# A change to a kernel

A Trainium2 kernel in raw Bass. Each change is traced through the code before it is run; then its result is given, and at the end why.

## The inputs

From the reference program:

~~~python
kernel_name = 'mk_conv_preact_d2_conv_nchw192_r2_d7508c'
~~~

The reference program's inputs, by name, type and shape:

~~~text
x: float32 [8, 96, 48, 48]
L0_conv_in_proj_w: float32 [384, 96]
L0_conv_conv_w: float32 [192, 1, 3, 3]
L0_conv_conv_b: float32 [192]
L0_conv_x_proj_w: float32 [4, 44, 192]
L0_conv_dt_w: float32 [4, 192, 12]
L0_conv_dt_b: float32 [4, 192]
L0_conv_A_logs: float32 [768, 16]
L0_conv_Ds: float32 [768]
L0_conv_ln_w: float32 [192]
L0_conv_ln_b: float32 [192]
L0_conv_out_proj_w: float32 [96, 192]
L1_conv_w_qkv: float32 [288, 96]
L1_conv_w_dw: float32 [288, 1, 3, 3]
L1_conv_w_proj: float32 [96, 96]
~~~

## The kernel

This version passes the check below. Parts that the changes do not touch are left out, as marked.

~~~python
from contextlib import ExitStack
import numpy as np
import concourse.bass as bass
from concourse import mybir
F32 = mybir.dt.float32
BF16 = mybir.dt.bfloat16
ALU = mybir.AluOpType
ACT = mybir.ActivationFunctionType
C, H, W = 96, 48, 48
L = H * W
HL = L // 2
DI, DA, DB = 192, 128, 64
K, N, R = 4, 16, 12
PC = 384
NPC = L // PC
# ... lines 16 to 19 left out
SPG = TG * SPT
DSTEPS = NG * SPG
BODY = 2 * SPG
NS = NG // 2
# ... lines 24 to 27 left out
MB = L // 128
# ... lines 29 to 46 left out
STRETCHES = K * NS
# ... lines 48 to 53 left out
COPY_O, DEN_MM, DEN_LN, DEN_EXP, DIVIDE, PROJ_MM, PROJ_EV, RESIDUAL = 1, 3, 3, 4, 5, 8, 8, 16
# ... lines 55 to 83 left out
    before = {x: order[i - ring] if i >= ring else None for i, x in enumerate(order)}
# ... lines 85 to 89 left out
        self.engine, self.sem, self.base, self.count, self.n = engine, sem, b * count, count, 0
# ... lines 91 to 94 left out
    def wait(self, n=None):
# ... lines 96 to 101 left out
def build(nc, NB, a, out):
    ctx = ExitStack()
    with ctx:
        def sb(name, shape, dt=F32):
            return ctx.enter_context(nc.sbuf_tensor(name, shape, dt))
        def sem(name):
            return ctx.enter_context(nc.semaphore(name))
# ... lines 109 to 125 left out
        group_mean = sb("group_mean", [C, C])
# ... lines 127 to 130 left out
        gn_eps = sb("gn_eps", [128, 1])
        xres = sb("xres", [C, L])
# ... lines 133 to 154 left out
        f_mv = sb("f_mv", [C, 2])
        f_gn = sb("f_gn", [C, 6])
        xs = ut_buf[0][0:C, :]
# ... lines 158 to 167 left out
        yt = [hc_buf[:, 0:L], hc_buf[:, L:2 * L]]
# ... lines 169 to 184 left out
        ps = ctx.enter_context(nc.psum_tensor("ps", [128, 8, 512], F32))
# ... lines 186 to 188 left out
        xn_dram = nc.dram_tensor("xn_scratch", [NB, C, L], F32).ap()
        u_dram = nc.dram_tensor("u_scratch", [NB, 2, DI, L], F32).ap()
        xd_dram = nc.dram_tensor("xd_scratch", [NB, 2, 128, L], F32).ap()
        part_dram = nc.dram_tensor("part_scratch", [2, NG, 3, 32, L], BF16).ap()
        delta_dram = nc.dram_tensor("delta_scratch", [2, DI, L], F32).ap()
        y_dram = nc.dram_tensor("y_scratch", [2, DI, L], F32).ap()
        qk_dram = nc.dram_tensor("qk_scratch", [2, HEADS, 3, HD, L], BF16).ap()
        names = """w_loaded const_set eps_set skip_summed xr_loaded gn_stat gn_mean gn_dev gn_var
# ... lines 197 to 203 stand in the diff
            pj_done pj_ev xo_done out_stored dve_chain""".split()
        s = {n: sem(n) for n in names}
# ... lines 206 to 217 left out
        def bank(i, p=128, n=PC):
            return ps[0:p, i, 0:n]
        def rows(c):
            hf = c // (NPC // 2)
# ... lines 222 to 234 left out
        def of_batch(dram, b):
            return dram[bass.ds(b, 1)]
# ... lines 237 to 267 left out
        def job_split(engine, kidx, q, j, name, first):
# ... lines 269 to 271 left out
            def own(stage):
                engine.wait_ge(s["job_pool"], BI * NP + place(POOL_JOBS, j, stage))
            if name == "add":
                engine.wait_ge(s["job_act"], BI * NA + place(ACT_JOBS, j, "ln"))
# ... lines 276 to 297 left out
            ins.then_inc(s["job_pool"], 1)
# ... lines 299 to 301 left out
        def chunk(kk, i):
            cc = SPT - 1 - i if KS_ORDER[kk] >= 2 else i
            return slice(cc * SC, (cc + 1) * SC)
# ... lines 305 to 307 left out
        def even_count(fb):
            if isinstance(fb, int) and fb < 2:
                return 6 * fb
            return fb * 6 + 6
        def odd_count(fb):
# ... lines 313 to 318 stand in the diff
                 (conv_bias[0], "conv_b_a"), (conv_bias[1], "conv_b_b"), (x_proj[0], "x_proj_a"),
                 (x_proj[1], "x_proj_b"), (dt_proj[0], "dt_proj_a"), (dt_proj[1], "dt_proj_b"),
# ... lines 321 to 324 left out
                 (pick_channel, "pick_channel"), (sum_states, "sum_states"), (group_mean, "group_mean"),
                 (mean192, "mean192"), (head_ones, "head_ones"), (ident, "ident"), (pick_den, "pick_den")]
        W_LOADED = 16 * len(loads)
        def apart(engine):
            engine.sem_inc(passed[engine.engine], 1)
# ... lines 330 to 346 stand in the diff
            for q in range(NS):
                with engine.Fori(0, 1):
# ... lines 349 to 351 left out
        def _(sp):
# ... lines 353 to 357 left out
            def load_delta(kidx, kk, n):
# ... lines 359 to 364 left out
                if not (isinstance(kidx, int) and kidx == 0 and n < RD):
                    sp.wait_ge(s["h_ready"], kidx * DSTEPS + n - (RD - 1))
# ... lines 367 to 383 left out
            def store_y(kk, q, j0, j1):
                for j in range(j0, j1):
                    rows8 = y_dram[kk // 2, 8 * 2 * TG * q:8 * 2 * TG * (q + 1), j * YP:(j + 1) * YP]
                    src = y_acc[8 * j:8 * j + 8, 2 * TG * YP * q:2 * TG * YP * (q + 1)]
                    sp.dma_start(rows8.rearrange("(t d) r -> d t r", d=8),
                                 src.rearrange("p (t r) -> p t r", r=YP)).then_inc(s["y_stored"], 16)
            def store_delta(kidx, kk, q, j):
# ... lines 391 to 396 left out
                else:
                    for hf in range(2):
                        sp.dma_start(delta_dram[kk % 2, DA:DI, hf * HL + q * PC:hf * HL + (q + 1) * PC],
                                     d[64 * hf:64 * hf + 64, :]).then_inc(delta_stored[0], 16)
            def store_job(kidx, kk, q, j):
                BI = kidx * NS + q
                sp.wait_ge(s["job_pool"], BI * NP + place(POOL_JOBS, j, "u2"))
# ... lines 404 to 411 left out
            def load_job(b, kidx, k, q, j):
# ... lines 413 to 415 left out
                else:
                    sp.wait_ge(s["job_pool"], BI * NP + place(POOL_JOBS, 0, "times_u"))
                    apart(sp)
                    sp.wait_ge(s["dt_mm"], BI * JOBS + 2)
# ... lines 420 to 422 left out
                if j < 2:
                    cols = piece(2 * q + j)
                    sp.dma_start(job_d[:, piece(j)], d_src[r:r + R, cols]).then_inc(job_loaded[j], 16)
                    sp.dma_start(job_u[:, piece(j)], u_src[0:DA, cols]).then_inc(job_loaded[j], 16)
                else:
                    for hf in range(2):
                        cols = slice(hf * HL + q * PC, hf * HL + (q + 1) * PC)
                        sp.dma_start(job_d[:, piece(hf)], d_src[r:r + R, cols]).then_inc(job_loaded[j], 16)
                        sp.dma_start(job_u[64 * hf:64 * hf + 64, 0:PC], u_src[DA:DI, cols])\
                          .then_inc(job_loaded[j], 16)
            def front_step(fb, f, t):
                if f == 0:
                    if t == 0:
                        at_least(sp, "f_xd", fb * 12)
                        apart(sp)
                        at_least(sp, "f_uts", fb * 48)
# ... lines 439 to 445 stand in the diff
                    c, n = f - 1, fb * CHUNKS + f - 1
# ... lines 447 to 452 left out
                    if t == 20:
# ... lines 454 to 456 left out
                        sp.dma_start(dst[0:DA, piece(c)], uc[0][:, :]).then_inc(s["f_us"], 16)
                        sp.dma_start(dst[DA:DI, piece(c)], uc[1][:, :]).then_inc(s["f_us"], 16)
# ... lines 459 to 463 left out
                else:
                    if f == CHUNKS + 1 and t == 5:
# ... lines 466 to 470 left out
                        sp.dma_start(dst[0:DA, :], ut_buf[0][:, :]).then_inc(s["f_uts"], 16)
# ... lines 472 to 474 left out
                    for i in range(3):
                        if t == 10 + 6 * i:
# ... lines 477 to 479 left out
                            sp.dma_start(of_batch(xd_dram, fb)[0, 1, :, piece(c)], xd_stage[:, :])\
                              .then_inc(s["f_xds"], 16)
            def load_chunk(fb, c):
                at_least(sp, "f_in", 2 * (fb * CHUNKS + c))
                apart(sp)
# ... lines 485 to 495 stand in the diff
                    front_step(fb, c + 1, 20)
                    front_step(fb, c + 1, 23)
                front_step(fb, CHUNKS + 1, 5)
            def store_odd(fb, c):
                sp.wait_ge(s["f_xd"], fb * 12 + 6 + c + 1)
                apart(sp)
                sp.dma_start(of_batch(xd_dram, fb)[0, 1, :, piece(c)], odd_stage[c % 3]).then_inc(f_xo[c % 3], 16)
            def front_stored(fb):
                inside = isinstance(fb, int) and fb == 1
# ... lines 505 to 524 left out
            def next_keys(ab, i, c):
                sp.wait_ge(s["s_done"], (ab * STRETCHES + i) * PIECES + (c + 1) * (PIECES // SPT))
                load_keys(1, c)
            def stretch(b, kk, q, ab, more):
# ... lines 529 to 535 left out
                if same and q == 1:
                    if kk:
                        sp.wait_ge(s["hc_ready"], kidx * DSTEPS)
                    load_rep(b, kk + 1, 0)
                for t in range(BODY):
# ... lines 541 to 586 left out
                    if t == JOB_START[1] + 12 and last and same:
                        BI = (kidx + 1) * NS + q
                        sp.wait_ge(s["ubc"], kidx * DSTEPS + q * BODY + SPG)
# ... lines 590 to 594 left out
                if not last:
                    sp.wait_ge(s["ubc"], kidx * DSTEPS + (q + 1) * BODY)
                    load_st(kk, 2 * q + 3)
                elif same:
                    sp.wait_ge(s["ubc"], (kidx + 1) * DSTEPS)
                    load_st(kk + 1, 1)
                    for c in range(1, SPT):
                        sp.wait_ge(s["hc_ready"], (kidx + 1) * DSTEPS - (SPT - c))
# ... lines 603 to 617 left out
            def first_queries_keys():
                load_queries(0)
                for c in range(SPT):
# ... lines 621 to 626 stand in the diff
                front_stored(0)
                for q in range(NS):
# ... lines 629 to 660 left out
            def before_enter(b, fb):
# ... lines 662 to 664 left out
                for n in range(LEAD):
                    if n == 3:
                        if fb is not None:
# ... lines 668 to 670 left out
                        apart(sp)
                    first_deltas(b * K, 0, n)
# ... lines 673 to 689 stand in the diff
                sp.dma_start(out[bass.ds(ab, 1), :, :].rearrange("b c l -> (b c) l"), xres[:, :])\
                  .then_inc(s["out_stored"], 16)
# ... lines 692 to 712 stand in the diff
                    sp.wait_ge(part_stored[1], ((b + 1) * K + 1) * (NS * 64))
                    apart(sp)
                    sp.wait_ge(delta_stored[0], ((b + 1) * K + 1) * (NS * 48))
                    apart(sp)
# ... lines 717 to 722 stand in the diff
                    before_enter(b + 1, fb)
            def attention(ab):
# ... lines 725 to 728 left out
                for i in range(STRETCHES):
                    if i + 1 < STRETCHES:
                        sp.wait_ge(s["s_done"], (ab * STRETCHES + i) * PIECES + 1)
# ... lines 732 to 738 left out
        def _(pool):
            def front_step(fb, f, t):
                if f == 0 and 14 <= t < 17:
                    i = t - 14
                    if i == 0:
                        pool.wait_ge(s["f_std"], (fb + 1) * 2)
                        apart(pool)
                    x = xs[:, i * SC:(i + 1) * SC]
                    pool.tensor_scalar(x, x, f_gn[:, 0:1], f_gn[:, 4:5], ALU.subtract, ALU.mult)\
                        .then_inc(s["f_norm"], 1)
                if f in (1, CHUNKS) and t == 0:
                    n = fb * CHUNKS + f - 1
                    at_least(pool, "f_in", 2 * n)
                    apart(pool)
                    lo = 0 if f == 1 else 9
                    pool.memset(xc[:, lo * W:(lo + 1) * W], 0.0).then_inc(s["f_edge"], 1)
                if 2 <= f <= CHUNKS + 1 and t in (1, 2):
                    c, n = f - 2, fb * CHUNKS + f - 2
                    if t == 1:
                        pool.wait_ge(s["f_gelu"], 2 * n + 2)
                        apart(pool)
                        if c == 0:
                            pool.wait_ge(s["f_xn"], (fb + 1) * 16)
                            apart(pool)
                        dst = ut_buf[0][:, :].rearrange("p (w h) -> p h w", h=H)[:, 8 * c:8 * c + 8, :]
                        pool.tensor_copy(dst, square(uc[0][:, :])).then_inc(s["f_ut"], 1)
                    else:
                        dst = ut_buf[1][0:64, :].rearrange("p (w h) -> p h w", h=H)[:, 8 * c:8 * c + 8, :]
# ... lines 767 to 774 stand in the diff
                if c == 3:
                    front_step(fb, CHUNKS, 0)
# ... lines 777 to 781 left out
            def leftover(f, t, n):
                if t == DIVIDE:
                    pool.wait_ge(s["den_act"], f * 2)
                    pool.tensor_tensor(att_o, att_o, att_r, ALU.mult).then_inc(s["on_ready"], 1)
                if t == RESIDUAL:
                    pool.wait_ge(s["pj_ev"], f)
                    x = xres[:, bass.ds(n * PC, PC)]
                    pool.tensor_tensor(x, x, att_p, ALU.add).then_inc(s["xo_done"], 1)
            def last_leftover(ab):
                for t in (DIVIDE, RESIDUAL):
# ... lines 792 to 798 stand in the diff
                        for t in range(BODY):
                            X = kidx * DSTEPS + q * BODY + t
                            tile, v = divmod(t, SPT)
                            if first and tile == 0:
                                pool.wait_ge(rep_loaded[1][v], 16 * (kidx + 1))
                            if v == 0 and not (first and tile < 2):
                                pool.wait_ge(s["hc_used"], kidx * (NG * TG) + q * (2 * TG) + (tile - 1))
                            pool.wait_ge(s["h_ready"], X + 1)
                            pool.tensor_tensor(hc[tile % 2][:, chunk(kk, v)], h_ring[t % 2], rep_third(1, kk, v),
                                               ALU.mult).then_inc(s["hc_ready"], 1)
                            if ab is not None and not (first and kk == 0):
                                leftover(ab * STRETCHES + kk * NS + q, t, chunk_before(kk, q, first))
                            if inside and kk * NS + q < FRONT:
                                front_step(1, kk * NS + q, t)
                            if kk + 1 < K or more:
                                for when, j, _, name in POOL_JOBS:
                                    if when == t:
                                        job_split(pool, kidx + 1, q, j, name, False)
                    stretches(pool, stretch)
                if ab is not None:
                    last_leftover(ab)
# ... lines 820 to 843 left out
        def _(act):
# ... lines 845 to 850 left out
            def group_std(b):
                act.wait_ge(s["gn_var"], b + 1)
                act.activation(gn[:, 2:3], ps[0:C, 7, 1:2], ACT.Sqrt, bias=gn_eps[0:C, :]).then_inc(s["gn_std"], 1)
            def job_stage(kidx, k, q, j, name, bk, first):
                BI = kidx * NS + q
                d, m = jobs_f[j % 2]
                bias = dt_bias[j // 2][:, k:k + 1]
                def own(stage):
                    act.wait_ge(s["job_act"], BI * NA + place(ACT_JOBS, j, stage))
                if name == "abs":
                    if j == 2:
                        act.wait_ge(s["job_pool"], BI * NP + place(POOL_JOBS, 0, "u2"))
                        act.wait_ge(delta_stored[0], BI * 48 + 16)
                    elif not first:
                        act.wait_ge(s["job_pool"], BI * NP)
                        act.wait_ge(delta_stored[j], BI * (48, 16)[j])
                    act.wait_ge(s["dt_mm"], BI * JOBS + j + 1)
                    ins = act.activation(d, bank(bk), ACT.Abs, bias=bias)
                elif name == "relu":
                    ins = act.activation(m, bank(bk), ACT.Relu, bias=bias)
# ... lines 871 to 873 left out
                else:
                    own("exp")
                    ins = act.activation(d, d, ACT.Ln, bias=1.0)
                ins.then_inc(s["job_act"], 1)
            def front_step(fb, f, t):
# ... lines 879 to 885 stand in the diff
                    act.activation(f_gn[:, 4:5], f_gn[:, 2:3], ACT.Exp, scale=-0.5).then_inc(s["f_std"], 1)
                if 1 <= f <= CHUNKS:
                    c, n = f - 1, fb * CHUNKS + f - 1
                    if t in (5, 7):
# ... lines 890 to 897 left out
                        act.copy(dst, square(ps[0:p, front_bank(fb), 0:XC])).then_inc(s["f_pad"], 1)
                    if t == 13:
# ... lines 900 to 905 left out
                        act.copy(uc[0][:, :], bank(front_bank(fb))).then_inc(s["f_pre"], 1)
# ... lines 907 to 928 left out
            def front_pads(fb, c):
                n = fb * CHUNKS + c
                for i, p in ((0, 128), (1, 64)):
# ... lines 932 to 937 left out
                    act.copy(dst, square(ps[0:p, i, 0:XC])).then_inc(s["f_pad"], 1)
            def front_part(fb, c, part):
                n = fb * CHUNKS + c
                if part == "gelu":
# ... lines 942 to 951 left out
                    act.activation(uc[1][:, :], bank(3, 64), ACT.Gelu, bias=conv_bias[1][0:64, :])\
                        .then_inc(s["f_gelu"], 1)
                    act.activation(uc[0][:, :], bank(2), ACT.Gelu, bias=conv_bias[0][:, :])\
# ... lines 955 to 958 left out
                else:
# ... lines 960 to 966 stand in the diff
                    front_part(fb, c, "out")
            def project_out(fb, i):
                act.wait_ge(s["f_xp"], fb * 12 + i + 1)
                apart(act)
                if i >= CHUNKS and not (isinstance(fb, int) and fb == 1):
                    c = i - CHUNKS
                    if not (isinstance(fb, int) and fb == 0 and c < 3):
# ... lines 974 to 979 left out
                act.copy(xd_stage[:, :], bank(front_bank(fb))).then_inc(s["f_xd"], 1)
            def stretch(b, kk, q, first, ab, more, scan=True):
# ... lines 982 to 992 left out
                for t in range(BODY):
                    if scan:
                        n = kidx * DSTEPS + q * BODY + t
                        act.wait_ge(delta_loaded[t % RD], ((kidx * NS + q) * (BODY // RD) + (t // RD + 1)) * 16)
                        apart(act)
                        act.activation(da_ring[t % RD], da_ring[t % RD], ACT.Exp,
                                       scale=a_cols[:, bass.ds(q * (2 * TG) + (k * NG * TG + t // SPT), 1)])\
                            .then_inc(s["da_ready"], 1)
# ... lines 1001 to 1004 left out
                    for p in step_scores(t, scan and att_first) if att else ():
                        m, h = divmod(p, HG)
                        if h == 0 and not (att_first and m < 2):
                            act.wait_ge(s["pv_done"], f * MB + (m - 1))
# ... lines 1009 to 1015 left out
            def leftover(f, t, den_bank, proj_bank):
                if t == DEN_LN:
                    act.wait_ge(s["den_done"], f)
                    act.activation(att_r, bank(den_bank), ACT.Ln, scale=NEAR_1).then_inc(s["den_act"], 1)
                if t == DEN_EXP:
                    act.wait_ge(s["den_act"], f * 2 - 1)
                    act.activation(att_r, att_r, ACT.Exp, scale=-1.0).then_inc(s["den_act"], 1)
# ... lines 1023 to 1046 stand in the diff
                for c in range(NPC + 1):
                    if c < NPC:
# ... lines 1049 to 1062 left out
                for c in range(NPC):
# ... lines 1064 to 1069 left out
                    act.activation(zg[c % 2][1][part, :], ps[part, j + 1, 0:PC], ACT.Gelu).then_inc(s["z_act"], 1)
# ... lines 1071 to 1082 left out
                for n in range(NORMS + 1):
# ... lines 1084 to 1088 left out
                    if n:
                        x = nrt[(n - 1) % 2]
                        act.wait_ge(s["n_max"], b * NORMS + n)
                        act.activation(x, x, ACT.Ln).then_inc(s["n_ln"], 1)
# ... lines 1093 to 1102 left out
                    act.wait_ge(s["a_r1"], b * 2 + o + 1)
                    act.copy(parts[t][1], qkv[t]).then_inc(s["a_s2"], 1)
# ... lines 1105 to 1111 stand in the diff
            dve.memset(gn_eps[:, :], GN_EPS).then_inc(s["eps_set"], 1)
            dve.wait_ge(s["w_loaded"], W_LOADED)
# ... lines 1114 to 1117 left out
            def group_norm(b, chain, x):
# ... lines 1119 to 1126 left out
                dve.scalar_tensor_tensor(out=gn[:, 3:4], in0=gn[:, 1:2], scalar=gn[:, 1:2], in1=mv[:, 1:2],
                                         op0=ALU.mult, op1=ALU.add).then_inc(s["gn_dev"], 1)
# ... lines 1129 to 1132 left out
            def front_step(fb, f, t):
                if f:
                    return
                if 3 <= t < 6:
                    if t == 3:
                        dve.wait_ge(s["f_loaded"], (fb + 1) * 16)
                        apart(dve)
                    for c in (2 * (t - 3), 2 * (t - 3) + 1):
                        dve.bn_stats(f_stats[:, 6 * c:6 * c + 6], xs[:, piece(c)]).then_inc(s["f_stat"], 1)
                if t == 6:
                    dve.wait_ge(s["f_stat"], fb * 7 + 6)
                    apart(dve)
                    dve.bn_aggr(f_mv[:, :], f_stats[:, :]).then_inc(s["f_stat"], 1)
# ... lines 1146 to 1152 stand in the diff
                       .then_inc(s["f_dev"], 1)
                    dve.wait_ge(s["f_dev"], fb * 3 + 2)
                    apart(dve)
                    dve.scalar_tensor_tensor(out=f_gn[:, 3:4], in0=f_gn[:, 1:2], scalar=f_gn[:, 1:2],
                                             in1=f_mv[:, 1:2], op0=ALU.mult, op1=ALU.add)\
                       .then_inc(s["f_dev"], 1)
# ... lines 1159 to 1174 left out
            def mult_b(kidx, kk, q, t, first):
                if first and t < SPT:
                    dve.wait_ge(rep_loaded[0][t], 16 * (kidx + 1))
                dve.wait_ge(s["ubc"], kidx * DSTEPS + q * BODY + (t + 1))
                dve.tensor_tensor(u_slot(t), u_slot(t), rep_third(0, kk, t % SPT), ALU.mult)\
                   .then_inc(s["b_ready"], 1)
            def scan_chunk(kidx, kk, q, t, first):
                X = kidx * DSTEPS + q * BODY + t
                back = KS_ORDER[kk] >= 2
                dve.wait_ge(s["da_ready"], X + 1)
                if not (first and t < 2):
                    dve.wait_ge(s["hc_ready"], X - 1)
                if not (first and t == 0):
                    dve.wait_ge(s["h_ready"], X)
                dve.wait_ge(s["b_ready"], X + 1)
# ... lines 1190 to 1196 left out
                dve.tensor_tensor_scan(o, d0, d1, init, ALU.mult, ALU.add).then_inc(s["h_ready"], 1)
            def y_evacuate(kidx, q, T, add, parts_of=None):
                if parts_of is not None:
                    dve.wait_ge(s["q_stored"], (parts_of + 1) * 48)
                dve.wait_ge(s["hc_used"], kidx * NT + q * (2 * TG) + (T + 1))
                dst = y_acc[:, bass.ds(q * (2 * TG * YP) + T * YP, YP)]
                if add:
                    dve.tensor_tensor(dst, bank(BANK_Y, n=YP), dst, ALU.add).then_inc(s["y_ev"], 1)
                else:
                    dve.tensor_copy(dst, bank(BANK_Y, n=YP)).then_inc(s["y_ev"], 1)
            def leftover(f, t):
                if t == COPY_O:
                    dve.wait_ge(s["pv_done"], f * MB)
                    dve.tensor_copy(att_o, bank(BANK_PV)).then_inc(s["o_copied"], 1)
            def stretch(b, kk, q, first, ab, more, scan=True):
# ... lines 1212 to 1214 left out
                for t in range(BODY):
                    if scan:
                        mult_b(kidx, kk, q, t, first)
                        if kk == 2 and first and t == 2 * SPT:
                            dve.wait_ge(s["y_stored"], b * (2 * NS * 256) + NS * 256)
# ... lines 1220 to 1222 left out
                    if att and not att_first:
                        leftover(ab * STRETCHES + kk * NS + q, t)
                    if scan and inside and kk * NS + q < FRONT:
# ... lines 1226 to 1257 stand in the diff
                                                   op0=ALU.mult, op1=ALU.add)
                ins.then_inc(s["y_summed"], 1)
                dve.wait_ge(s["y_summed"], b + 1)
                def both(c):
                    part, cols = rows(c)
                    return ((0, slice(0, 128), y[0][:, piece(c)]), (1, part, y[1][part, cols]))
# ... lines 1264 to 1269 left out
                dve.wait_ge(s["xr_loaded"], (b + 1) * 16)
# ... lines 1271 to 1294 left out
                for n in range(NORMS + 1):
# ... lines 1296 to 1302 left out
                    if n:
                        dve.wait_ge(s["n_rt"], b * NORMS + n)
                        x = qkv[SPLIT[(n - 1) // 2]][:, ((n - 1) % 2) * HL:((n - 1) % 2 + 1) * HL]
                        dve.tensor_tensor(x, x, nrt[(n - 1) % 2], ALU.mult).then_inc(s["n_mul"], 1)
# ... lines 1307 to 1310 left out
                def values(j):
                    m0, m1 = 4 * j, min(4 * j + 4, MB)
                    dve.wait_ge(s["v_tr"], b * 5 + j + 1)
                    src = ps[:, 5 - j, 0:(m1 - m0) * C].rearrange("p (m d) -> p m d", d=HD)
                    dve.tensor_copy(v_cols[:, m0 * HEADS:m1 * HEADS, 0:HD], src).then_inc(s["v_ev"], 1)
                for o, t in enumerate(SPLIT):
                    dve.wait_ge(s["a_s1"], b * 2 + o + 1)
                    dve.tensor_tensor(qkv[t], qkv[t], parts[t][0], ALU.subtract).then_inc(s["a_r1"], 1)
                    values(o)
                for o, t in enumerate(SPLIT):
# ... lines 1321 to 1325 left out
                    dve.tensor_tensor(parts[t][2], qkv[t], parts[t][1], ALU.subtract).then_inc(s["a_s3"], 1)
# ... lines 1327 to 1335 left out
        def _(pe):
            pe.wait_ge(s["w_loaded"], W_LOADED)
            def group_stats(b):
                pe.wait_ge(s["gn_stat"], b + 1)
                pe.matmul(ps[0:C, 7, 0:1], group_mean[:, :], mv[:, 0:1], start=True, stop=True)\
                  .then_inc(s["gn_mean"], 1)
                pe.wait_ge(s["gn_dev"], b + 1)
                pe.matmul(ps[0:C, 7, 1:2], group_mean[:, :], gn[:, 3:4], start=True, stop=True)\
                  .then_inc(s["gn_var"], 1)
                pe.wait_ge(s["xn_ready"], b + 1)
            def front_step(fb, f, t):
                if f == 0:
# ... lines 1348 to 1358 stand in the diff
                    if t == 4:
                        pe.wait_ge(s["f_chunk"], (n + 1) * 16)
                        if c in (0, CHUNKS - 1):
                            pe.wait_ge(s["f_edge"], fb * 2 + (1 if c == 0 else 2))
                        if c == 0:
                            pe.wait_ge(s["f_std"], (fb + 1) * 2)
                        else:
                            pe.wait_ge(s["f_xd"], fb * 12 + c)
                        pe.matmul(bank(front_bank(fb), n=XC), in_proj[:, 0:DA], xc[:, :], start=True, stop=True)\
                          .then_inc(s["f_in"], 1)
                    if t == 6:
                        pe.wait_ge(s["f_pad"], 2 * n + 1)
                        pe.matmul(bank(front_bank(fb), 64, XC), in_proj[:, DA:DI], xc[:, :], start=True, stop=True)\
                          .then_inc(s["f_in"], 1)
                    if 8 <= t < 13:
                        if t == 8:
                            pe.wait_ge(s["f_pad"], 2 * n + 2)
                        conv_taps(fb, 0, 2 * (t - 8))
                    if 14 <= t < 19:
                        if t == 14:
                            pe.wait_ge(s["f_pre"], n - CHUNKS + 1)
                            apart(pe)
                        conv_taps(fb, 1, 2 * (t - 14))
                    if t == 21:
                        pe.wait_ge(s["f_gelu"], 2 * n + 2)
                        pe.matmul(bank(front_bank(fb)), x_proj[0][:, 0:128], uc[0][:, :], start=True, stop=False)
                        pe.matmul(bank(front_bank(fb)), x_proj[1][0:64, 0:128], uc[1][:, :], start=False, stop=True)\
                          .then_inc(s["f_xp"], 1)
                else:
                    for i in range(3):
                        if t == 6 + 6 * i:
                            odd_projection(fb, 3 * (f - CHUNKS - 1) + i)
# ... lines 1391 to 1410 left out
            def front_chunk(fb, c):
# ... lines 1412 to 1423 left out
                if c == 0:
                    pe.wait_ge(s["f_std"], (fb + 1) * 2)
                else:
                    pe.wait_ge(s["f_xd"], fb * 12 + c)
                pe.matmul(bank(BANK_Y), x_proj[0][:, 0:128], uc[0][:, :], start=True, stop=False)
# ... lines 1429 to 1436 stand in the diff
            def conv_taps(fb, i, tap0):
                p = (128, 64)[i]
                for tap in range(tap0, min(tap0 + 2, 9)):
                    ins = pe.matmul(square(bank(front_bank(fb), p)), conv_w[i][:, tap * p:(tap + 1) * p],
# ... lines 1441 to 1446 left out
            def broadcast_u(kidx, kk, q, t, first):
                X = kidx * DSTEPS + q * BODY + t
                if not (first and t < 2):
                    pe.wait_ge(s["h_ready"], X - 1)
                src = st[t // SPG][:, chunk(kk, t % SPT)]
                pe.matmul(u_slot(t, 0, 512), pick(t), src[:, 0:512], start=True, stop=True)
                pe.matmul(u_slot(t, 512, SC), pick(t), src[:, 512:SC], start=True, stop=True).then_inc(s["ubc"], 1)
            def sum_tile(kidx, q, T, i, first=False):
                if i == 0:
                    pe.wait_ge(s["hc_ready"], kidx * DSTEPS + q * BODY + (T + 1) * SPT)
                    if not (first and T == 0):
                        pe.wait_ge(s["y_ev"], kidx * NT + q * (2 * TG) + T)
# ... lines 1459 to 1462 left out
                if i == 3:
                    ins.then_inc(s["hc_used"], 1)
            def values(hg, f, m, wait_copied):
                pe.wait_ge(s["exp_done"], f * PIECES + (m + 1) * HG)
                if wait_copied:
                    pe.wait_ge(s["o_copied"], f)
                for h in range(HG):
                    ins = pe.matmul(ps[32 * h:32 * h + 13, BANK_PV, 0:PC], v_cols[:, m * HEADS + hg * HG + h, :],
                                    probs[(m % 2) * HG + h], start=(m == 0), stop=(m == MB - 1))
                ins.then_inc(s["pv_done"], 1)
            def denominators(f, bk):
                pe.wait_ge(s["o_copied"], f)
                pe.matmul(bank(bk), pick_den[:, :], att_o, start=True, stop=True).then_inc(s["den_done"], 1)
            def project(hg, f, bk):
                pe.wait_ge(s["on_ready"], f)
                pe.matmul(bank(bk, C), proj_w[:, hg * C:(hg + 1) * C], att_o, start=True, stop=True)\
                  .then_inc(s["pj_done"], 1)
# ... lines 1480 to 1489 left out
            def stretch(b, kk, q, first, ab, more, scan=True):
# ... lines 1491 to 1541 left out
                for t in range(BODY):
# ... lines 1543 to 1563 left out
                    if att and t == 0 and prev:
                        values(prev_hg, f - 1, MB - 1, False)
                    while now and next_m * HG + HG - 1 < now[0]:
                        values(hg, f, next_m, next_m == 0 and prev)
                        next_m += 1
                    for p in now[2:]:
# ... lines 1570 to 1581 stand in the diff
                for q in range(NS):
                    for j in range(JOBS):
                        if j == 2:
                            pe.wait_ge(s["job_act"], q * NA + place(ACT_JOBS, 0, "relu"))
# ... lines 1586 to 1599 stand in the diff
                pe.wait_ge(s["y_summed"], b + 1)
                def over_channels(dst, w, x, c):
                    part, cols = rows(c)
# ... lines 1603 to 1664 left out
                for j in range(5):
                    for m in range(4 * j, min(4 * j + 4, MB)):
                        col = (m % 4) * C
                        ins = pe.transpose(ps[:, 5 - j, col:col + C], qkv[2][:, m * 128:(m + 1) * 128],
# ... lines 1669 to 1671 left out
                pe.wait_ge(s["v_ones"], b + 1)
                pe.wait_ge(s["pv_zero"], b + 1)
# ... lines 1674 to 1680 stand in the diff
    import numpy as np
    import concourse.bacc as bacc
    from concourse.bass_utils import run_bass_kernel_spmd
    x = np.asarray(inputs["x"])
    NB = x.shape[0]
    w = {n.replace("L0_conv_", "").replace("L1_conv_", "l1_"): np.asarray(v) for n, v in inputs.items()}
    def cols(m):
        return m[0:DA], np.concatenate([m[DA:DI], m[DA:DI]])
# ... lines 1689 to 1745 left out
~~~

## The check

Each version is built for the chip and then run in the instruction-level simulator with its race detector on. The run must end, and the outputs must be finite and agree with the reference within bounds. A version can fail by a data race, a semaphore race, a deadlock, NaN or inf, wrong values, a read of memory that it has not written, or a refusal by the build. The simulator fills memory that was never written with NaN and refuses most reads of bytes that still belong to an earlier tile.

## Change 1, to the kernel above

~~~diff
--- before.py
+++ after.py
@@ -197,7 +197,7 @@
             gn_std xn_ready xn_loaded pads_zero tap_mult tap_added
             f_loaded f_stat f_mean f_dev f_var f_std f_norm f_xn f_edge f_chunk f_in f_pad f_conv f_pre f_gelu
             f_ut f_ut1 f_us f_uts f_xp f_xd f_xds
-            dt_mm job_act job_pool ubc da_ready b_ready h_ready hc_ready hc_used y_ev y_stored y_loaded
+            dt_mm job_act job_pool ubc da_ready b_ready h_ready hc_ready hc_used y_ev y_stored y_loaded u_loaded
             y_summed ln_mean ln_cent ln_sq ln_var ln_log ln_rstd z_mm z_act g_ready o_mm o_ev
             qkv_mm qkv_ev qkv_zero qkv_conv n_sq n_ss n_max n_ln n_rt n_mul a_s1 a_r1 a_s2 a_s3 q_stored k_stored
             v_tr v_ev v_ones pv_zero qs_loaded s_done exp_done pv_done o_copied den_done den_act on_ready
@@ -313,6 +313,12 @@
             if isinstance(fb, int) and fb == 0:
                 return 0
             return fb * 32 - 32
+        def norms_done(fb):
+            if isinstance(fb, int) and fb < 2:
+                return 3 * fb + 1
+            return fb + 3
+        def stat_bank(fb):
+            return 1 if isinstance(fb, int) and fb == 1 else 2
         def front_bank(fb):
             return 1 if isinstance(fb, int) and fb == 1 else BANK_Y
         loads = [(in_proj, "in_projT"), (conv_w[0], "conv_w_a"), (conv_w[1], "conv_w_b"),
@@ -330,17 +336,17 @@
         def batches(engine, start, enter, directions, back, attention):
             start()
             enter(0)
-            directions(0, None, True)
+            directions(0, None, True, 2)
             back(0, 2)
             with engine.Fori(1, NB - 2) as b:
                 enter(b)
-                directions(b, b - 1, True)
+                directions(b, b - 1, True, b + 2)
                 back(b, b + 2)
             enter(NB - 2)
-            directions(NB - 2, NB - 3, True)
+            directions(NB - 2, NB - 3, True, None)
             back(NB - 2, None)
             enter(NB - 1)
-            directions(NB - 1, NB - 2, False)
+            directions(NB - 1, NB - 2, False, None)
             back(NB - 1, None)
             attention(NB - 1)
         def stretches(engine, body):
@@ -439,7 +445,7 @@
                         apart(sp)
                         sp.dma_start(xs, of_batch(a["x"], fb)[0]).then_inc(s["f_loaded"], 16)
                     if t == 19:
-                        sp.wait_ge(s["f_norm"], (fb + 1) * 3)
+                        sp.wait_ge(s["f_norm"], norms_done(fb))
                         apart(sp)
                         sp.dma_start(of_batch(xn_dram, fb)[0], xs).then_inc(s["f_xn"], 16)
                 elif f <= CHUNKS:
@@ -485,11 +491,11 @@
                 lo, hi = chunk_rows(c)
                 src = of_batch(xn_dram, fb)[0, :, (8 * c - 1 + lo) * W:(8 * c - 1 + hi) * W]
                 sp.dma_start(xc[:, lo * W:hi * W], src).then_inc(s["f_chunk"], 16)
-            def front_chunks(fb):
-                front_step(fb, 0, 19)
+            def first_chunk(fb):
                 sp.wait_ge(s["f_xn"], (fb + 1) * 16)
                 apart(sp)
                 load_chunk(fb, 0)
+            def front_chunks(fb):
                 for c in range(CHUNKS):
                     if c + 1 < CHUNKS:
                         load_chunk(fb, c + 1)
@@ -621,6 +627,8 @@
                     load_keys(0, c)
             def start():
                 front_step(0, 0, 0)
+                front_step(0, 0, 19)
+                first_chunk(0)
                 front_chunks(0)
                 for c in range(CHUNKS):
                     store_odd(0, c)
@@ -673,17 +681,17 @@
                 if fb is not None:
                     for i in (4, 5):
                         store_odd(fb, i)
-            def directions(b, ab, more):
+            def directions(b, ab, more, fb):
                 for kk in range(K):
                     kidx = b * K + kk
                     if kk + 1 == K and more:
                         front_stored(b + 1)
+                        if fb is not None:
+                            front_step(fb, 0, 0)
                     stretches(sp, lambda q, first: stretch(b, kk, q, ab, more))
                     if kk % 2:
                         sp.wait_ge(s["y_ev"], (kidx + 1) * NT)
                         store_y(kk, NS - 1, 0, 16)
-                if ab is not None:
-                    store_out(ab)
             def store_out(ab):
                 sp.wait_ge(s["xo_done"], (ab + 1) * STRETCHES)
                 apart(sp)
@@ -692,21 +700,6 @@
                 sp.wait_ge(s["out_stored"], (ab + 1) * 16)
                 apart(sp)
             def back(b, fb):
-                if fb is not None:
-                    front_step(fb, 0, 0)
-                sp.wait_ge(s["y_stored"], (b + 1) * (2 * NS * 256))
-                apart(sp)
-                sp.dma_start(y[0], y_dram[0, 0:DA, :]).then_inc(s["y_loaded"], 16)
-                sp.dma_start(yt[0], y_dram[1, 0:DA, :]).then_inc(s["y_loaded"], 16)
-                for hf in range(2):
-                    p = slice(64 * hf, 64 * hf + 64)
-                    sp.dma_start(y[1][p, :], y_dram[0, DA:DI, hf * HL:(hf + 1) * HL]).then_inc(s["y_loaded"], 16)
-                    sp.dma_start(yt[1][p, :], y_dram[1, DA:DI, :]).then_inc(s["y_loaded"], 16)
-                    sp.dma_start(u[1][p, :], of_batch(u_dram, b)[0, 0, DA:DI, hf * HL:(hf + 1) * HL])\
-                      .then_inc(s["y_loaded"], 16)
-                sp.dma_start(u[0], of_batch(u_dram, b)[0, 0, 0:DA, :]).then_inc(s["y_loaded"], 16)
-                sp.dma_start(xres[:, :], a["x"][bass.ds(b, 1), :, :].rearrange("b c l -> (b c) l"))\
-                  .then_inc(s["xr_loaded"], 16)
                 if not (isinstance(b, int) and b == NB - 1):
                     sp.wait_ge(part_stored[0], ((b + 1) * K + 1) * (NS * 128))
                     apart(sp)
@@ -717,6 +710,27 @@
                     sp.wait_ge(delta_stored[1], ((b + 1) * K + 1) * (NS * 16))
                     apart(sp)
                 sp.dma_start(xn, of_batch(xn_dram, b)[0]).then_inc(s["xn_loaded"], 16)
+                if fb is not None:
+                    front_step(fb, 0, 19)
+                sp.wait_ge(s["y_stored"], (b + 1) * (2 * NS * 256))
+                apart(sp)
+                if fb is not None:
+                    first_chunk(fb)
+                sp.dma_start(y[0], y_dram[0, 0:DA, :]).then_inc(s["y_loaded"], 16)
+                sp.dma_start(yt[0], y_dram[1, 0:DA, :]).then_inc(s["y_loaded"], 16)
+                for hf in range(2):
+                    p = slice(64 * hf, 64 * hf + 64)
+                    sp.dma_start(y[1][p, :], y_dram[0, DA:DI, hf * HL:(hf + 1) * HL]).then_inc(s["y_loaded"], 16)
+                    sp.dma_start(yt[1][p, :], y_dram[1, DA:DI, :]).then_inc(s["y_loaded"], 16)
+                sp.dma_start(u[0], of_batch(u_dram, b)[0, 0, 0:DA, :]).then_inc(s["u_loaded"], 16)
+                for hf in range(2):
+                    p = slice(64 * hf, 64 * hf + 64)
+                    sp.dma_start(u[1][p, :], of_batch(u_dram, b)[0, 0, DA:DI, hf * HL:(hf + 1) * HL])\
+                      .then_inc(s["u_loaded"], 16)
+                if not (isinstance(b, int) and b == 0):
+                    store_out(b - 1)
+                sp.dma_start(xres[:, :], a["x"][bass.ds(b, 1), :, :].rearrange("b c l -> (b c) l"))\
+                  .then_inc(s["xr_loaded"], 16)
                 if fb is not None:
                     front_chunks(fb)
                 if not (isinstance(b, int) and b == NB - 1):
@@ -767,8 +781,6 @@
                         pool.tensor_copy(dst, square(uc[1][:, :])[:, :, 0:24]).then_inc(s["f_ut"], 1)
             def transpose_chunk(fb, c):
                 if c == 0:
-                    for t in (14, 15, 16):
-                        front_step(fb, 0, t)
                     front_step(fb, 1, 0)
                 for t in (1, 2):
                     front_step(fb, c + 2, t)
@@ -792,7 +804,7 @@
                     leftover((ab + 1) * STRETCHES, t, NPC - 1)
             def chunk_before(kk, q, first):
                 return (kk % 2) * NS + q - 1 if not (first and kk == 2) else NPC - 1
-            def directions(b, ab, more):
+            def directions(b, ab, more, fb):
                 for kk in range(K):
                     kidx, inside = b * K + kk, ab is None
                     def stretch(q, first):
@@ -879,7 +891,7 @@
                 if f == 0 and t == 14:
                     act.wait_ge(s["f_var"], fb + 1)
                     apart(act)
-                    act.activation(f_gn[:, 2:3], ps[0:C, front_bank(fb), 0:1], ACT.Ln, bias=gn_eps[0:C, :])\
+                    act.activation(f_gn[:, 2:3], ps[0:C, stat_bank(fb), 0:1], ACT.Ln, bias=gn_eps[0:C, :])\
                         .then_inc(s["f_std"], 1)
                     act.wait_ge(s["f_std"], fb * 2 + 1)
                     apart(act)
@@ -960,7 +972,6 @@
                     project_out(fb, c)
                     front_step(fb, c + 2, 2)
             def first_chunks(fb, chunks):
-                front_step(fb, 0, 14)
                 front_pads(fb, 0)
                 for c in range(chunks):
                     front_part(fb, c, "gelu")
@@ -1023,24 +1034,27 @@
                 if t == PROJ_EV:
                     act.wait_ge(s["pj_done"], f)
                     act.activation(att_p, bank(proj_bank, C), ACT.Copy, scale=NEAR_1).then_inc(s["pj_ev"], 1)
-            def last_leftover(ab):
+            def last_leftover(ab, fb):
                 for t in (DEN_LN, DEN_EXP, PROJ_EV):
-                    leftover((ab + 1) * STRETCHES, t, 0, 1)
+                    if t == PROJ_EV and fb is not None:
+                        front_step(fb, 0, 14)
+                    if ab is not None:
+                        leftover((ab + 1) * STRETCHES, t, 0, 1)
             def start():
                 act.preload_act_table_set(LN_EXP_TABLES)
                 act.wait_ge(s["pads_zero"], 1)
+                front_step(0, 0, 14)
                 first_chunks(0, CHUNKS)
                 for i in range(CHUNKS):
                     project_out(0, CHUNKS + i)
                 for q in range(NS):
                     for when, j, _, name in ACT_JOBS:
                         job_stage(0, KS_ORDER[0], q, j, name, 4 + j % 2, q == 0)
-            def directions(b, ab, more):
+            def directions(b, ab, more, fb):
                 act.preload_act_table_set(LN_EXP_TABLES)
                 for kk in range(K):
                     stretches(act, lambda q, first: stretch(b, kk, q, first, ab, more))
-                if ab is not None:
-                    last_leftover(ab)
+                last_leftover(ab, fb)
             def back(b, fb):
                 if fb is not None:
                     first_chunks(fb, 2)
@@ -1105,7 +1119,7 @@
             def attention(ab):
                 for kk in range(K):
                     stretches(act, lambda q, first: stretch(None, kk, q, first, ab, False, False))
-                last_leftover(ab)
+                last_leftover(ab, None)
             batches(act, start, lambda b: None, directions, back, attention)
         @block.vector
         def _(dve):
@@ -1146,7 +1160,7 @@
                 if t == 10:
                     dve.wait_ge(s["f_mean"], fb + 1)
                     apart(dve)
-                    dve.tensor_copy(f_gn[:, 0:1], ps[0:C, front_bank(fb), 0:1]).then_inc(s["f_dev"], 1)
+                    dve.tensor_copy(f_gn[:, 0:1], ps[0:C, stat_bank(fb), 0:1]).then_inc(s["f_dev"], 1)
                     dve.wait_ge(s["f_dev"], fb * 3 + 1)
                     apart(dve)
                     dve.tensor_tensor(f_gn[:, 1:2], f_mv[:, 0:1], f_gn[:, 0:1], ALU.subtract)\
@@ -1226,32 +1240,45 @@
                         front_step(1, kk * NS + q, t)
                     if scan:
                         scan_chunk(kidx, kk, q, t, first)
+            def front_norm(fb):
+                dve.wait_ge(s["f_std"], (fb + 1) * 2)
+                apart(dve)
+                dve.tensor_scalar(xs, xs, f_gn[:, 0:1], f_gn[:, 4:5], ALU.subtract, ALU.mult)\
+                   .then_inc(s["f_norm"], 1)
+            def front_sums(fb):
+                for t in range(3, 7):
+                    front_step(fb, 0, t)
             def start():
-                for t in range(BODY):
-                    front_step(0, 0, t)
+                front_sums(0)
+                front_step(0, 0, 10)
+                front_norm(0)
                 for q in range(NS):
                     for when, j, _, name in POOL_JOBS:
                         job_split(dve, 0, q, j, name, q == 0)
-            def directions(b, ab, more):
+            def directions(b, ab, more, fb):
                 for kk in range(K):
                     kidx = b * K + kk
                     stretches(dve, lambda q, first: stretch(b, kk, q, first, ab, more))
+                    if kk + 1 == K and fb is not None:
+                        front_sums(fb)
                     for T in (2 * TG - 2, 2 * TG - 1):
                         y_evacuate(kidx, NS - 1, T, kk % 2)
                 if ab is not None:
                     leftover((ab + 1) * STRETCHES, COPY_O)
+                if fb is not None:
+                    front_step(fb, 0, 10)
             def back(b, fb):
                 chain = Chain(dve, s["dve_chain"], b, DVE_CHAIN)
                 if fb is not None:
-                    for t in range(BODY):
-                        front_step(fb, 0, t)
-                dve.wait_ge(s["y_loaded"], 144 * (b + 1))
+                    front_norm(fb)
+                dve.wait_ge(s["y_loaded"], 96 * (b + 1))
                 marks = [chain.mark(dve.tensor_tensor(square(y[0]), square(y[0]), swapped(yt[0]), ALU.add))]
                 for hf in range(2):
                     p = slice(64 * hf, 64 * hf + 64)
                     x = square(y[1][p, :])
                     ins = dve.tensor_tensor(x, x, swapped(yt[1][p, :])[:, 24 * hf:24 * hf + 24, :], ALU.add)
                 marks.append(chain.mark(ins))
+                dve.wait_ge(s["u_loaded"], 48 * (b + 1))
                 for t in range(2):
                     chain.wait(marks[t])
                     ins = dve.scalar_tensor_tensor(out=y[t], in0=u[t], scalar=skip_sum[t][:, :], in1=y[t],
@@ -1348,11 +1375,11 @@
                     if t == 9:
                         pe.wait_ge(s["f_stat"], fb * 7 + 7)
                         at_least(pe, "f_xd", fb * 12)
-                        pe.matmul(ps[0:C, front_bank(fb), 0:1], group_mean[:, :], f_mv[:, 0:1], start=True, stop=True)\
+                        pe.matmul(ps[0:C, stat_bank(fb), 0:1], group_mean[:, :], f_mv[:, 0:1], start=True, stop=True)\
                           .then_inc(s["f_mean"], 1)
                     if t == 13:
                         pe.wait_ge(s["f_dev"], fb * 3 + 3)
-                        pe.matmul(ps[0:C, front_bank(fb), 0:1], group_mean[:, :], f_gn[:, 3:4], start=True, stop=True)\
+                        pe.matmul(ps[0:C, stat_bank(fb), 0:1], group_mean[:, :], f_gn[:, 3:4], start=True, stop=True)\
                           .then_inc(s["f_var"], 1)
                 elif f <= CHUNKS:
                     c, n = f - 1, fb * CHUNKS + f - 1
@@ -1429,8 +1456,6 @@
                 pe.matmul(bank(BANK_Y), x_proj[1][0:64, 0:128], uc[1][:, :], start=False, stop=True)\
                   .then_inc(s["f_xp"], 1)
             def first_chunks(fb, chunks):
-                front_step(fb, 0, 9)
-                front_step(fb, 0, 13)
                 front_in(fb, 0)
                 for c in range(chunks):
                     front_chunk(fb, c)
@@ -1570,12 +1595,21 @@
                         score(p)
                     if scan and inside and kk * NS + q < FRONT:
                         front_step(1, kk * NS + q, t)
-            def last_leftover(ab):
-                f = (ab + 1) * STRETCHES
-                values(1, f - 1, MB - 1, False)
-                denominators(f, 0)
-                project(1, f, 1)
+            def last_leftover(ab, fb):
+                f = (ab + 1) * STRETCHES if ab is not None else None
+                if ab is not None:
+                    values(1, f - 1, MB - 1, False)
+                if fb is not None:
+                    front_step(fb, 0, 9)
+                if ab is not None:
+                    denominators(f, 0)
+                if fb is not None:
+                    front_step(fb, 0, 13)
+                if ab is not None:
+                    project(1, f, 1)
             def start():
+                front_step(0, 0, 9)
+                front_step(0, 0, 13)
                 first_chunks(0, CHUNKS)
                 for c in range(CHUNKS):
                     odd_projection(0, c)
@@ -1586,14 +1620,15 @@
                         elif q:
                             pe.wait_ge(s["job_act"], q * NA)
                         job(0, KS_ORDER[0], j, q, 4 + j % 2)
-            def directions(b, ab, more):
+            def directions(b, ab, more, fb):
                 for kk in range(K):
                     stretches(pe, lambda q, first: stretch(b, kk, q, first, ab, more))
                     for n in range(8 * TG - 6, 8 * TG):
                         sum_tile(b * K + kk, NS - 1, n // 4, n % 4)
-                if ab is not None:
-                    last_leftover(ab)
+                last_leftover(ab, fb)
             def back(b, fb):
+                if not (isinstance(b, int) and b == 0):
+                    pe.wait_ge(s["pj_ev"], b * STRETCHES)
                 if fb is not None:
                     first_chunks(fb, 2)
                     pe.wait_ge(s["f_pad"], 2 * (fb * CHUNKS + 3))
@@ -1674,7 +1709,7 @@
             def attention(ab):
                 for kk in range(K):
                     stretches(pe, lambda q, first: stretch(None, kk, q, first, ab, False, False))
-                last_leftover(ab)
+                last_leftover(ab, None)
             batches(pe, start, lambda b: None, directions, back, attention)
 def kernel(**inputs):
     import ml_dtypes
~~~

### Trace

1. Hunks in order.
 - New semaphore `u_loaded`. New helpers `norms_done` and `stat_bank` (bank 1 for fb=1, else bank 2).
 - `batches` passes `fb` into `directions`.
 - SP: the `f_norm` wait uses `norms_done`. `first_chunk` is split from `front_chunks`. `start` calls steps 0 and 19, then `first_chunk`.
 - SP: the xs load moves into `directions` before kk=3. `store_out` moves into `back`. The xn load moves ahead of the `y_stored` wait. The u loads count on `u_loaded`.
 - Pool: steps 14-16 leave `transpose_chunk`.
 - ACT: Ln reads `stat_bank`, and step 14 moves into `last_leftover` and `start`.
 - DVE: the copy reads `stat_bank`. New `front_norm` and `front_sums`. Waits are 96 and 48 per batch.
 - PE: statistics matmuls go to `stat_bank` and into `last_leftover`. `back` gains a `pj_ev` wait.

2. Do the `f_norm` counts agree? Batch 0: DVE `front_norm(0)` adds 1, and SP waits `3*0+1` = 1. Batch 1 still uses Pool steps 14, 15, 16 inside stretch 0, adding 3 for 4, and SP waits `3*1+1` = 4. Batch 2: DVE adds 1 for 5, and SP waits `2+3` = 5. Each later batch adds one, and `fb + 3` follows. Could another engine's increment meet a wait? DVE's increment for fb=2 needs `f_std` 6, which needs the xs load that SP issues after its wait for 4. Pool's for fb=1 needs `f_std` 4, after SP's wait for 1 and the next xs load. The increments come in order.

3. Load counts. `y_loaded` receives y[0], yt[0], and two each of y[1] and yt[1]: 6 x 16 = 96, matching `96 * (b + 1)`. `u_loaded` receives u[0] and two halves of u[1]: 48, matching `48 * (b + 1)`. The first read of u is `scalar_tensor_tensor(... in0=u[t] ...)`, after that wait. The earlier adds read y and yt only. Both waits demand the full count of the batch's DMAs, as the Trainium skill's DMA page requires, and the next batch's loads follow this batch's use.

4. Early xs load, aliasing `ut_buf[0][0:C]`. With b=0, fb=2, SP issues it before kk=3, after `at_least(sp, "f_xd", 24)` and `f_uts` 96. Front 1 takes steps f=0..8; three columns per stretch set with 12 `f_xd` per batch fit FRONT=9 and NS=3, so it ends with kk=2. `f_xd` covers PE's projections from ut_buf through the ACT copy; `f_uts` covers the stores. For a middle b=1, fb=3: `f_xd` 36 and `f_uts` 144 belong to front 2, run in back(0). `front_stored(b + 1)` already stood in that place. Whether ut_buf shares bytes with an attention buffer is in left-out lines; the printed ones show no such alias.

5. Can the end of `directions` lock up? For b>=1, f=(ab+1)*12.
 - DVE: `front_sums` waits `f_loaded` and DVE's own `f_stat`, then the y evacuations, then COPY_O, then step 10.
 - PE: last `sum_tile`s, `values`, matmul 9 (needs `f_stat`), `denominators` (needs COPY_O), matmul 13 (needs step 10's `f_dev`), `project` (needs Pool's DIVIDE).
 - ACT: DEN_LN, DEN_EXP, step 14 (needs `f_var`), PROJ_EV (needs `pj_done`).
 - The six trailing sum parts may wait for y evacuations, which wait `f_loaded`, whose SP waits concern an older front. DVE evacuates after `front_sums` with no need of matmul 9. DIVIDE needs `den_act` f*2, raised before step 14. No cycle.
 - For b=0 only front steps run: matmul 9, copy, matmul 13, Ln. `back` skips `pj_ev`.

6. PSUM bank 2. Who could still read it at matmul 9? If it is a u slot, its readers are DVE's multiply and scan. PE's last `sum_tile` waits `hc_ready` for the full BODY of the last stretch, and Pool raises that only after `h_ready`, so the scans are complete. DVE's copy precedes `f_dev` 3*fb+3, which PE awaits before matmul 13. ACT's Ln follows `f_var`. In `back` the GELU input shows conv uses bank 2; ACT itself waits `f_std` after the Ln before any later instruction, and PE's `f_xd`/`f_pad` chain follows it. The exact `f_pad` waits of `front_in` and `front_chunk` lie in left-out lines. DVE and ACT do not read the bank together: PE's matmul 13 stands between.

7. Was the old `f_stat` also protecting BANK_Y? Formerly `front_step(fb,0,9)` followed DVE's final evacuation. Now `front_sums` precedes it, so `f_stat` no longer proves the bank free. The statistics no longer write BANK_Y. The first x_proj matmul there waits `f_std` (fb+1)*2, reached through matmul 13 and step 10, which DVE issues after both evacuations; VectorE is a strict FIFO by the skill's PSUM page. That closes the removed protection.

8. Banks 0 and 1 in `back`. Project writes bank 1 and ACT's PROJ_EV reads it. Formerly `front_in` was behind step 14, itself behind PROJ_EV. Now step 14 precedes PROJ_EV, so `f_std` would not suffice. `pe.wait_ge(s["pj_ev"], b * STRETCHES)` supplies the order: at b=1, ab=0 ends with f=12 and `pj_ev` 12. At b=NB-1 the value is (NB-1)*12, the total of attention NB-2. Bank 0's Ln precedes that on ACT.

9. DVE normalisation. `tensor_scalar(xs, xs, f_gn[:, 0:1], f_gn[:, 4:5])` is SBUF to SBUF with exactly equal in-place ranges and fp32 [96,1] scalars of one dtype: legal. `f_std` implies both scalars are written and both matmuls done. bn_stats reads are closed by the `f_stat` 7*fb+6 wait. The xn_dram store waits `f_norm`; `first_chunk` waits `f_xn` before loading. Pool's ut copy for c=0 still waits `f_xn`.

10. Removing Pool's `f_std` wait exposes the memset of xc's edge. It still waits `f_in` 2*fb*CHUNKS, so the previous front has consumed xc. Edge rows and loaded rows are disjoint. PE still waits the pads' chain.

11. xres. At b=1, `store_out(0)` waits `xo_done` 12 and then `out_stored` 16 before the new xres load. DVE touches xres only after `xr_loaded`. At b=0 nothing was accumulated. At b=NB-1, `store_out(NB-2)` runs once. The final store belongs to `attention`, whose SP lines are left out but called the same helper's place before.

12. xn and y loads before attention's last leftover. SP has waited `y_ev` (kidx+1)*NT, so hc_buf under yt is free and the scan is done. At NB-1 the xn load precedes `y_stored`. Would it overwrite y_acc? For other batches the waits before it are on part and delta stores, which points to job or part buffers. The definitions of xn, y and u are left out, so an overlap with y_acc or attention buffers cannot be shown. The loads of y from y_dram still follow `y_stored`.

13. Weighing. Counts, deadlock order, bank 1 and xres all close on printed lines; bank 2 also rests on `f_pad` waits in left-out lines. The riskiest new access is PE's early front matmul into bank 1 after projection, closed by the new `pj_ev` wait; the residual risk is the hidden aliases of ut_buf, xn, y and u, which would give a data race. The forecast is a pass.

Verdict before the run: it passes the check (chance of passing: 77 in 100).

### Result

The version passed the check. It also gave the right result on a Trainium2 chip.

## Why change 1 passed

A near version failed with a data race:

~~~text
PsumBankConflict: PSUM bank conflict (core 0): PE WRITE(ps) and the earlier Activation READ(ps) both use PSUM bank 1, partitions 0-31, and nothing orders them: the earlier instruction is Activation instruction #9336 and engine PE is only synchronized with Activation instructions through #9335.
Prior Instruction I-28396 : ACT Activation wait:S[pj_done]>=72 out=[dt.float32@job_buf_set+2688:[[3840, 96], [1, 384]]] in=[dt.float32@ps_set+512:[[4096, 96], [1, 384]], 0, 0.00048828125, 0] func=ActivationFunctionType.Copy  update:S[pj_ev]++1
[cut]
~~~

From that version to this one:

~~~diff
--- before.py
+++ after.py
@@ -1628,7 +1628,7 @@
                 last_leftover(ab, fb)
             def back(b, fb):
+                if not (isinstance(b, int) and b == 0):
+                    pe.wait_ge(s["pj_ev"], b * STRETCHES)
                 if fb is not None:
-                    if not (isinstance(b, int) and b == 0):
-                        pe.wait_ge(s["pj_ev"], b * STRETCHES)
                     first_chunks(fb, 2)
                     pe.wait_ge(s["f_pad"], 2 * (fb * CHUNKS + 3))
~~~

The easiest place to break is PSUM bank 1. ACT's last `PROJ_EV` copy reads `bank(proj_bank, C)` with bank 1, and PE writes that bank again in `back`.

Before the change, two chains held PE. With a front, `f_std` came after `PROJ_EV`. Without one, `store_out(ab)` made SP wait for `xo_done`, which Pool raises after `pj_ev`. Only then came the y loads, and PE waits on `y_summed`.

The change breaks both: step 14 now precedes `PROJ_EV`, and `store_out(b - 1)` follows the y and u loads. The unconditional `pe.wait_ge(s["pj_ev"], b * STRETCHES)` for b>0 replaces both.

The near version had that wait only under `fb is not None`. Its message names the ACT copy waiting `pj_done` 72, ordered with PE only through #9335. With 12 stretches that is b=6, likely NB-2 of 8 batches, where `fb` is None. The PE write is not printed; likely it is one that follows `y_summed`.

The deciding rule comes from the message and agrees with the Trainium skill's PSUM page: accesses by two engines to one bank and quadrant need an order.

The trace in hindsight. The forecast was right. Step 8 decided it: it saw `f_std` lose its force and found the `pj_ev` wait, including its value at NB-1. It considered only `front_in` as formerly protected. Step 11 checked xres but missed that moving `store_out` also removed PE's order on batches without a front, the case that the near version fails. Step 4 guessed FRONT=9 and the placing of columns; steps 6 and 12 left bank 2 waits and buffer aliases to lines not printed. The pass settles those doubts for the checked run, and the chip run gave the right result.

To carry over. When a store's wait moves behind loads, or a normalisation step moves ahead of a PSUM evacuation, trace which later PE writes relied on either order, and do so separately for batches with and without a front.
